# A change to a kernel

A Trainium2 kernel in Tile for eight cores. Each change is traced through the code before it is run; then its result is given, and at the end why.

## The inputs

From the reference program:

~~~python
kernel_name = 'mk_seq_preln_d1_jaxref_r4_1f2186'
~~~

The reference program's inputs, by name, type and shape, before any split over the cores:

~~~text
L0_attn_x: bfloat16 [1, 4096, 512]
L0_attn_A_log: bfloat16 [512, 16]
L0_attn_D: bfloat16 [512]
L0_attn_x_proj_w: bfloat16 [160, 512]
L0_attn_dt_proj_w: bfloat16 [512, 128]
L0_attn_dt_proj_b: bfloat16 [512]
L0_ffn_router_logits: bfloat16 [512, 8]
L0_ffn_gating_einsum: bfloat16 [8, 2, 512, 512]
L0_ffn_linear: bfloat16 [8, 512, 512]
L0_ffn_per_expert_scale: bfloat16 [8]
L0_ffn_router_scale: bfloat16 [512]
~~~

## The kernel

This version passes the check below.

~~~python
import concourse.tile as tile
import concourse.bass as bass
from concourse import mybir
F32 = mybir.dt.float32
BF = mybir.dt.bfloat16
OP = mybir.AluOpType
AF = mybir.ActivationFunctionType
AX = mybir.AxisListType
ET = mybir.EngineType
G = [list(range(8))]
MESH = ("core_a", "core_b", "hbm")
CH = [128, 128, 128, 128]
NC = len(CH)
BASE = [8 * sum(CH[:c]) for c in range(NC)]
def input_shard_spec():
    return {
        "L0_attn_A_log": (MESH, None),
        "L0_ffn_gating_einsum": (MESH, None, None, None),
    }
def kernel(tc, ins, outs):
    nc = tc.nc
    x = ins["L0_attn_x"]
    out = outs[0]
    pid = nc.sync.partition_id()
    dld = [nc.dram_tensor(f"dld{c}", [64, 8, n], F32) for c, n in enumerate(CH)]
    bcd = [nc.dram_tensor(f"bcd{c}", [32, 8, n], F32) for c, n in enumerate(CH)]
    rud = [nc.dram_tensor(f"rud{c}", [128, 8, n], BF) for c, n in enumerate(CH)]
    yrd = [nc.dram_tensor(f"yrd{c}", [n, 8, 64], F32) for c, n in enumerate(CH[:-1])]
    ogd = [nc.dram_tensor(f"ogd{c}", [n, 8, 512], BF) for c, n in enumerate(CH)]
    with tc.sbuf_pool(name="w", bufs=1) as W, tc.sbuf_pool(name="sc", bufs=2) as A:
        early_cm = tc.sbuf_pool(name="early", bufs=1)
        E = early_cm.__enter__()
        xb = W.tile([128, NC, 512], BF, name="xb")
        wx = E.tile([128, 512], BF, name="wx")
        wbc = E.tile([32, 512], BF, name="wbc")
        wdt = E.tile([128, 4, 128], BF, name="wdt")
        brow = W.tile([1, 8, 2, 64], BF, name="brow")
        gl = E.tile([128, 8, 512], BF, name="gl")
        dbc = W.tile([128, 512], BF, name="dbc")
        alog = E.tile([8, 128], BF, name="alog")
        rw = E.tile([128, 4, 8], BF, name="rw")
        rs = E.tile([4, 128], BF, name="rs")
        pes = W.tile([128, 8], BF, name="pes")
        def ldx(c):
            n = CH[c]
            nc.sync.dma_start(out=xb[0:n, c, :], in_=x[0, bass.ds(pid * n + BASE[c], n), :])
        nc.scalar.dma_start(out=wx[:], in_=ins["L0_attn_x_proj_w"][0:128, :])
        nc.scalar.dma_start(out=wdt[:], in_=ins["L0_attn_dt_proj_w"].rearrange("(a p) r -> p a r", p=128))
        ldx(0)
        nc.sync.dma_start(out=wbc[:], in_=ins["L0_attn_x_proj_w"][128:160, :])
        for k in range(2):
            nc.sync.dma_start(out=brow[:, :, k, :], in_=ins["L0_attn_dt_proj_b"].rearrange("(o s d) -> o s d", o=1, s=8))
        nc.sync.dma_start(out=gl[:], in_=ins["L0_ffn_gating_einsum"][0].rearrange("g (a p) f -> p (g a) f", p=128))
        nc.sync.dma_start(out=alog[:], in_=ins["L0_attn_A_log"].rearrange("(j d) n -> j (d n)", j=8))
        nc.sync.dma_start(out=dbc[:], in_=ins["L0_attn_D"][:].partition_broadcast(128))
        for c in range(1, NC):
            ldx(c)
        nc.sync.dma_start(out=rw[:], in_=ins["L0_ffn_router_logits"].rearrange("(a p) e -> p a e", p=128))
        nc.sync.dma_start(out=rs[:], in_=ins["L0_ffn_router_scale"].rearrange("(a p) -> a p", p=128))
        nc.sync.dma_start(out=pes[:], in_=ins["L0_ffn_per_expert_scale"][:].partition_broadcast(128))
        nhalf = W.tile([128, 1], F32, name="nhalf")
        idb = W.tile([128, 128], BF, name="idb")
        idf = W.tile([128, 128], F32, name="idf")
        seld = W.tile([128, 8, 128], BF, name="seld")
        idd = W.tile([128, 2, 128], BF, name="idd")
        sel32 = W.tile([128, 4, 32], F32, name="sel32")
        ones = W.tile([1, 128], BF, name="ones")
        nc.vector.memset(nhalf[:], -0.5)
        nc.vector.memset(ones[:], 1.0)
        kw = dict(allow_small_or_imprecise_dtypes=True)
        it = E.tile([128, 128], F32, name="it")
        nc.gpsimd.iota(it[:], pattern=[[-1, 128]], base=0, channel_multiplier=1, **kw)
        nc.vector.tensor_scalar(idf[:], it[:], 0.0, None, OP.is_equal)
        nc.vector.tensor_copy(idb[:], idf[:])
        it2 = E.tile([128, 2, 2, 64], F32, name="it2")
        nc.gpsimd.iota(it2[:], pattern=[[-64, 2], [0, 2], [-1, 64]], base=0, channel_multiplier=1, **kw)
        nc.vector.tensor_scalar(idd[:], it2[:].rearrange("p a b c -> p a (b c)"), 0.0, None, OP.is_equal)
        def consts():
            t1 = E.tile([128, 1024], BF, name="t1")
            it3 = E.tile([128, 8, 8, 16], BF, name="it3")
            nc.gpsimd.iota(it3[:], pattern=[[-8, 8], [-1, 8], [0, 16]], base=0, channel_multiplier=1, **kw)
            i3 = it3[:].rearrange("p a b c -> p (a b c)")
            nc.vector.tensor_scalar(t1[:], i3, 0.0, None, OP.is_equal)
            nc.vector.scalar_tensor_tensor(seld[:].rearrange("p a b -> p (a b)"), i3, 64.0, t1[:], OP.is_equal, OP.add)
            it5 = E.tile([128, 4, 32], F32, name="it5")
            t2 = E.tile([128, 128], F32, name="t2")
            nc.gpsimd.iota(it5[:], pattern=[[128, 4], [-16, 32]], base=0, channel_multiplier=1, **kw)
            i5 = it5[:].rearrange("p a b -> p (a b)")
            nc.vector.tensor_scalar(t2[:], i5, 0.0, None, OP.is_ge)
            nc.vector.scalar_tensor_tensor(sel32[:].rearrange("p a b -> p (a b)"), i5, 15.0, t2[:], OP.is_le, OP.mult)
        wxT = W.tile([128, 4, 128], BF, name="wxT")
        wbcT = W.tile([128, 4, 32], BF, name="wbcT")
        wdtT = W.tile([128, 8, 2, 64], BF, name="wdtT")
        asc = W.tile([128, 8], F32, name="asc")
        rwf = W.tile([128, 4, 8], F32, name="rwf")
        wg = W.tile([128, 8, 4, 1024], BF, name="wg")
        hlast = W.tile([128, 8], F32, name="hlast")
        yrl = W.tile([128, 8, 64], F32, name="yrl")
        shared = [d[:] for d in dld + bcd + rud + yrd + ogd] + [wg[:].rearrange("p r a h -> p (r a h)"), yrl[:].rearrange("p a b -> p (a b)")]
        cc_cm = tc.collective(replica_groups=G, shared_outs=shared, sems=5 * NC + 4)
        cc = cc_cm.__enter__()
        sems = list(cc.sems)
        def exchange(dst, src, **kw):
            sem = sems.pop()
            inc = cc.remote_dma_broadcast_einops(dst, src, remote_sem=sem, **kw)
            cc.wait_inc(sem, inc, acquire=[dst])
        A2A = dict(rearrange="R P S F -> S P R F")
        AG = dict(repeat="R p f -> S p R f")
        with tc.psum_pool(name="qps", bufs=1) as Q:
            def bank(tag, shape, dt=F32):
                return Q.tile(shape, dt, name=tag, bufs=2)
            xds, recus, BCs = {}, {}, {}
            def prologue(c):
                n = CH[c]
                st = A.tile([128, 6], F32, name="st")
                mv = A.tile([128, 2], F32, name="mv")
                rstd = A.tile([128, 1], F32, name="rstd")
                xc = xb[0:n, c, :]
                nc.vector.bn_stats(st[0:n], xc)
                nc.vector.bn_aggr(mv[0:n], st[0:n])
                nc.vector.tensor_scalar(rstd[0:n], mv[0:n, 1:2], 1e-5, None, OP.add)
                nc.gpsimd.tensor_tensor(rstd[0:n], rstd[0:n], nhalf[0:n], OP.pow)
                yield
                u = A.tile([128, 512], F32, name="u", bufs=1)
                uh = A.tile([128, 512], BF, name="uh", bufs=1)
                ul = A.tile([128, 512], BF, name="ul", bufs=1)
                nc.vector.tensor_scalar(u[0:n], xc, mv[0:n, 0:1], rstd[0:n], OP.subtract, OP.mult)
                nc.scalar.copy(uh[0:n], u[0:n])
                nc.vector.tensor_sub(ul[0:n], u[0:n], uh[0:n])
                xd = A.tile([128, 512], F32, name="xd")
                nc.gpsimd.tensor_mul(xd[0:n], u[0:n], dbc[0:n])
                nc.gpsimd.tensor_add(xd[0:n], xd[0:n], xc)
                xds[c] = xd
                yield
                uT = A.tile([128, 4, 2, n], BF, name="uT", bufs=1)
                for k, src in enumerate((uh, ul)):
                    tp = bank("gp", [128, 4, n], BF)
                    for a in range(4):
                        nc.tensor.transpose(tp[:, a, :], src[0:n, a * 128:(a + 1) * 128], idb[0:n, 0:n])
                    if k:
                        nc.vector.tensor_copy(uT[:, :, k, :], tp[:])
                    else:
                        nc.scalar.copy(uT[:, :, k, :], tp[:])
                yield
                ps_r = bank("up", [128, n])
                ps_b = bank("up", [32, n])
                for dst, w in ((ps_r, wxT), (ps_b, wbcT)):
                    for k in range(2):
                        for a in range(4):
                            nc.tensor.matmul(dst[:], w[:, a, :], uT[:, a, k, :], start=(a + k == 0), stop=(a + k == 4))
                drh = A.tile([128, n], BF, name="drh", bufs=1)
                drl = A.tile([128, n], BF, name="drl", bufs=1)
                nc.scalar.copy(drh[:], ps_r[:])
                nc.vector.tensor_sub(drl[:], ps_r[:], drh[:])
                paybc = A.tile([32, n], F32, name="paybc", bufs=1)
                nc.scalar.copy(paybc[:], ps_b[:])
                yield
                sp = A.tile([128, 8, n], F32, name="sp", bufs=1)
                payu = A.tile([128, 8, n], BF, name="payu", bufs=1)
                for hf in range(2):
                    ps = bank("gp", [128, 4, n])
                    for i in range(4):
                        s = 4 * hf + i
                        nc.tensor.matmul(ps[:, i, :], brow[:, s].rearrange("p a b -> p (a b)"), ones[:, 0:n], start=True, stop=False)
                        lw = wdtT[:, s].rearrange("p a b -> p (a b)")
                        nc.tensor.matmul(ps[:, i, :], lw, drh[:], start=False, stop=False)
                        nc.tensor.matmul(ps[:, i, :], lw, drl[:], start=False, stop=True)
                    nc.scalar.activation(sp[:, 4 * hf:4 * hf + 4, :], ps[:], AF.Softplus)
                for hf in range(2):
                    pu = bank("up", [128, 4, n])
                    for i in range(4):
                        s = 4 * hf + i
                        for k in range(2):
                            nc.tensor.matmul(pu[:, i, :], idd[:, s % 2, :], uT[:, s // 2, k, :], start=(k == 0), stop=(k == 1))
                    sl = slice(4 * hf, 4 * hf + 4)
                    nc.vector.tensor_mul(payu[0:64, sl, :], sp[0:64, sl, :], pu[0:64])
                    nc.vector.tensor_mul(sp[64:128, sl, :], sp[64:128, sl, :], pu[64:128])
                exchange(dld[c][:], sp[0:64], **A2A)
                yield
                nc.scalar.copy(payu[64:128], sp[64:128])
                nc.vector.tensor_sub(payu[64:128], sp[64:128], payu[64:128])
                exchange(bcd[c][:], paybc[:], **AG)
                exchange(rud[c][:], payu[:], **A2A)
                yield
            def ldbc(c):
                T = 8 * CH[c]
                r = []
                recus[c] = A.tile([128, 8, CH[c]], BF, name="recu")
                nc.sync.dma_start(out=recus[c][:], in_=rud[c][:])
                for k in range(2):
                    t = A.tile([128, T], F32, name="Bq" if k == 0 else "Cq")
                    nc.sync.dma_start(out=t[:], in_=bcd[c][16 * k:16 * k + 16].rearrange("p r t -> p (r t)").unsqueeze(0).broadcast_to([8, 16, T]))
                    r.append(t)
                BCs[c] = r
            def wprep():
                tp = bank("gp", [128, 4, 128], BF)
                for a in range(4):
                    nc.tensor.transpose(tp[:, a, :], wx[:, a * 128:(a + 1) * 128], idb[:])
                nc.scalar.copy(wxT[:], tp[:])
                tp = bank("gp", [128, 4, 128], BF)
                for a in range(4):
                    nc.tensor.transpose(tp[:, a, :], wdt[:, a, :], idb[:])
                for k in range(2):
                    nc.vector.tensor_copy(wdtT[:, :, k, :], tp[:].rearrange("p a (s d) -> p (a s) d", s=2))
                tp = bank("up", [128, 4, 32], BF)
                for a in range(4):
                    nc.tensor.transpose(tp[:, a, :], wbc[:, a * 128:(a + 1) * 128], idb[0:32, 0:32])
                nc.scalar.copy(wbcT[:], tp[:])
            def wprep2():
                sm = bank("up", [128, 64], BF)
                nc.tensor.transpose(sm[:, 0:8], alog[:], idb[0:8, 0:8])
                nc.tensor.transpose(sm[:, 32:36], rs[:], idb[0:4, 0:4])
                nc.scalar.activation(asc[:], sm[:, 0:8], AF.Exp)
                nc.vector.tensor_scalar(asc[:], asc[:], -1.0, None, OP.mult)
                rsT = E.tile([128, 4], F32, name="rsT")
                nc.vector.tensor_scalar(rsT[:], sm[:, 32:36], float(512.0 ** -0.5), None, OP.mult)
                for a in range(4):
                    nc.vector.tensor_scalar(rwf[:, a, :], rw[:, a, :], rsT[:, a:a + 1], None, OP.mult)
            wgT = E.tile([128, 4, 1024], BF, name="wgT")
            def wgate(a):
                tpu = Q.tile([128, 2, 512], BF, name="du")
                for m in range(8):
                    nc.tensor.transpose(tpu[:, m // 4, (m % 4) * 128:(m % 4 + 1) * 128], gl[:, m, a * 128:(a + 1) * 128], idb[:])
                nc.vector.tensor_copy(wgT[:, a, :], tpu[:].rearrange("p a b -> p (a b)"))
            def wsend(a):
                exchange(wg[:, :, a, :], wgT[:, a, :], **AG)
            steps = [(c, j) for c in range(NC) for j in range(8)]
            X, Y, DU, yps, yrs = {}, {}, {}, {}, {}
            def ld(s):
                if s >= len(steps):
                    return
                c, j = steps[s]
                T = 8 * CH[c]
                if j == 0:
                    ldbc(c)
                X[s] = A.tile([128, T], F32, name="X", bufs=5)
                nc.sync.dma_start(out=X[s][:], in_=dld[c][8 * j:8 * j + 8].rearrange("p r t -> p (r t)").unsqueeze(1).broadcast_to([8, 16, T]))
            def duB(s):
                if s >= len(steps):
                    return
                c, j = steps[s]
                n = CH[c]
                DU[s] = Q.tile([128, 8 * n], F32, name="du")
                for g in range(2):
                    nc.tensor.matmul(DU[s][:, g * 4 * n:(g + 1) * 4 * n], seld[:, j, :], recus[c][:, 4 * g:4 * g + 4, :], start=True, stop=True)
            def ex(s):
                if s >= len(steps):
                    return
                c, j = steps[s]
                nc.scalar.activation(X[s][:], X[s][:], AF.Exp, scale=asc[:, j:j + 1])
            def db(s):
                if s >= len(steps):
                    return
                c, j = steps[s]
                Y[s] = A.tile([128, 8 * CH[c]], F32, name="Y", bufs=3)
                nc.vector.tensor_mul(Y[s][:], DU[s][:], BCs[c][0][:])
            def sc(s):
                c, j = steps[s]
                T = 8 * CH[c]
                nc.vector.tensor_tensor_scan(Y[s][:], X[s][:], Y[s][:], 0.0 if c == 0 else hlast[:, j:j + 1], OP.mult, OP.add)
                if c < NC - 1:
                    nc.scalar.copy(hlast[:, j:j + 1], Y[s][:, T - 1:T])
            def pm(s):
                c, j = steps[s]
                nc.gpsimd.tensor_mul(X[s][:], Y[s][:], BCs[c][1][:])
            def ns(s):
                if s < 0:
                    return
                c, j = steps[s]
                n = CH[c]
                if j == 0:
                    yps[c] = Q.tile([128, 2, 2 * n], F32, name="y")
                for g in range(4):
                    nc.tensor.matmul(yps[c][32 * g:32 * g + 32, j // 4, :], sel32[:, j % 4, :], X[s][:, g * 2 * n:(g + 1) * 2 * n],
                                     start=(j % 4 == 0), stop=(j % 4 == 3), tile_position=(0, 32 * g), skip_group_check=True)
            M = {}
            def post(c):
                n = CH[c]
                ysb = A.tile([128, 2, 2 * n], F32, name="u2T", bufs=1)
                nc.scalar.copy(ysb[:], yps[c][:])
                yT = bank("gp", [128, 2, 2, 128])
                for jh in range(2):
                    for tb in range(2):
                        nc.tensor.transpose(yT[0:n, jh, tb, :], ysb[:, jh, tb * n:(tb + 1) * n], idf[:])
                yt = A.tile([128, 8, 64], F32, name="yt", bufs=1)
                for jh in range(2):
                    nc.scalar.copy(yt[0:n, :, jh * 32:(jh + 1) * 32].rearrange("p (g t) c -> p t g c", t=2),
                                   yT[0:n, jh].rearrange("p t (g c) -> p t g c", g=4))
                if c < NC - 1:
                    yr = A.tile([128, 8, 64], F32, name="yr", bufs=1)
                    exchange(yrd[c][:], yt[0:n], **A2A)
                    nc.sync.dma_start(out=yr[0:n], in_=yrd[c][:])
                else:
                    yr = yrl
                    exchange(yr[0:n], yt[0:n], **A2A)
                yield
                yield
                x1 = A.tile([128, 512], F32, name="x1")
                st = A.tile([128, 6], F32, name="st")
                mv = A.tile([128, 2], F32, name="mv")
                rstd = A.tile([128, 1], F32, name="rstd")
                r2 = A.tile([128, 1], F32, name="r2")
                nc.vector.tensor_add(x1[0:n], yr[0:n].rearrange("p a b -> p (a b)"), xds[c][0:n])
                nc.vector.bn_stats(st[0:n], x1[0:n])
                nc.vector.bn_aggr(mv[0:n], st[0:n])
                nc.vector.tensor_scalar(rstd[0:n], mv[0:n, 1:2], 1e-5, None, OP.add)
                nc.gpsimd.tensor_tensor(rstd[0:n], rstd[0:n], nhalf[0:n], OP.pow)
                yield
                u2 = A.tile([128, 512], F32, name="u", bufs=1)
                nc.vector.tensor_scalar(u2[0:n], x1[0:n], mv[0:n, 0:1], rstd[0:n], OP.subtract, OP.mult)
                nc.vector.tensor_mul(r2[0:n], mv[0:n, 1:2], rstd[0:n])
                nc.vector.tensor_mul(r2[0:n], r2[0:n], rstd[0:n])
                nc.vector.tensor_scalar(r2[0:n], r2[0:n], 1e-6, None, OP.add)
                nc.gpsimd.tensor_tensor(r2[0:n], r2[0:n], nhalf[0:n], OP.pow)
                tps = bank("gp", [128, 4, n])
                for a in range(4):
                    nc.tensor.transpose(tps[:, a, :], u2[0:n, a * 128:(a + 1) * 128], idf[0:n, 0:n])
                u2T = A.tile([128, 4, n], F32, name="u2T", bufs=1)
                u2b = A.tile([128, 4, n], BF, name="u2b")
                nc.scalar.copy(u2T[:], tps[:])
                nc.scalar.copy(u2b[:], tps[:])
                yield
                lps = bank("up", [128, 8])
                for a in range(4):
                    nc.tensor.matmul(lps[0:n], u2T[:, a, :], rwf[:, a, :], start=(a == 0), stop=(a == 3))
                lg = A.tile([128, 16], F32, name="lg")
                mx = A.tile([128, 8], F32, name="mx")
                nm = A.tile([128, 1], F32, name="nm")
                rep = A.tile([128, 16], F32, name="rep")
                exx = A.tile([128, 8], F32, name="exx")
                wt = A.tile([128, 8], F32, name="wt")
                sm = A.tile([128, 1], F32, name="sm")
                nc.vector.memset(lg[0:n, 8:16], -3e38)
                nc.vector.tensor_scalar(lg[0:n, 0:8], lps[0:n], r2[0:n], None, OP.mult)
                nc.vector.max(mx[0:n], lg[0:n, 0:8])
                nc.vector.tensor_scalar(nm[0:n], mx[0:n, 0:1], -1.0, None, OP.mult)
                nc.vector.memset(mx[0:n, 2:8], -3e38)
                nc.vector.match_replace(rep[0:n], mx[0:n], lg[0:n], 3e38)
                nc.scalar.activation(exx[0:n], lg[0:n, 0:8], AF.Exp, bias=nm[0:n])
                nc.vector.tensor_tensor(wt[0:n], rep[0:n, 0:8], lg[0:n, 0:8], OP.not_equal)
                nc.vector.tensor_mul(wt[0:n], wt[0:n], exx[0:n])
                nc.vector.reduce_sum(sm[0:n], wt[0:n], axis=AX.X)
                nc.vector.reciprocal(sm[0:n], sm[0:n])
                nc.vector.scalar_tensor_tensor(wt[0:n], wt[0:n], sm[0:n], pes[0:n], OP.mult, OP.mult)
                wtp = bank("up", [8, n])
                nc.tensor.transpose(wtp[:], wt[0:n], idf[0:n, 0:n])
                wT = A.tile([8, n], BF, name="wT", bufs=1)
                nc.vector.tensor_copy(wT[:], wtp[:])
                wb = A.tile([128, 8, n], BF, name="wb", bufs=1)
                for hf in range(2):
                    wbp = bank("up", [128, 4, n])
                    for i in range(4):
                        e = 4 * hf + i
                        nc.tensor.matmul(wbp[:, i, :], idb[0:8, e:e + 1].broadcast_to([8, 128]), wT[:], start=True, stop=True)
                    nc.scalar.copy(wb[:, 4 * hf:4 * hf + 4, :], wbp[:])
                M[c] = dict(x1=x1, u2b=u2b, wb=wb)
                experts.extend((c, e) for e in range(8))
                yield
            experts, GU, ACT_ = [], {}, {}
            def uw(k):
                c, e = k
                m = M[c]
                n = CH[c]
                t = A.tile([128, 4, n], BF, name="u2w", bufs=3)
                nc.gpsimd.tensor_mul(t[:], m["u2b"][:], m["wb"][:, e:e + 1, :].broadcast_to([128, 4, n]))
                m[e] = t
            def gu(k):
                c, e = k
                m = M[c]
                n = CH[c]
                gp = bank("gp", [128, 4, n])
                up = bank("up", [128, 4, n])
                for kk, (dst, src) in enumerate(((gp, m["u2b"]), (up, m[e]))):
                    for h in range(4):
                        for a in range(4):
                            o = kk * 512 + h * 128
                            nc.tensor.matmul(dst[:, h, :], wg[:, e, a, o:o + 128], src[:, a, :], start=(a == 0), stop=(a == 3))
                GU[k] = (gp, up)
            def act(k):
                c, e = k
                n = CH[c]
                gp, up = GU.pop(k)
                ge = A.tile([128, 4, n], BF, name="ge")
                ub = A.tile([128, 4, n], BF, name="ub")
                nc.scalar.activation(ge[:], gp[:], AF.Gelu_apprx_tanh)
                nc.scalar.copy(ub[:], up[:])
                ACT_[k] = (ge, ub)
            def mul(k):
                c, e = k
                n = CH[c]
                ge, ub = ACT_.pop(k)
                ac = A.tile([128, 4, n], BF, name="ac")
                nc.vector.tensor_mul(ac[:], ub[:], ge[:])
                ACT_[k] = ac
            def dn(k):
                c, e = k
                n = CH[c]
                ac = ACT_.pop(k)
                if e == 0:
                    M[c]["acc"] = Q.tile([128, 512], F32, name="acc")
                acc = M[c]["acc"]
                for h in range(4):
                    nc.tensor.matmul(acc[0:n], ac[:, h, :], lin[:, e, h, :], start=(e == 0 and h == 0), stop=(e == 7 and h == 3), skip_group_check=True)
                if e == 7:
                    ob = A.tile([128, 512], BF, name="ob", bufs=1)
                    nc.vector.tensor_add(ob[0:n], acc[0:n], M[c]["x1"][0:n])
                    exchange(ogd[c][:], ob[0:n], **AG)
                    nc.sync.dma_start(out=out[0, BASE[c]:BASE[c] + 8 * n, :].rearrange("(r p) f -> p r f", p=n), in_=ogd[c][:])
            p0 = prologue(0)
            next(p0)
            next(p0)
            wprep()
            for _ in p0:
                pass
            consts()
            wprep2()
            for a in range(4):
                wgate(a)
            for a in range(4):
                wsend(a)
            early_cm.__exit__(None, None, None)
            lin_cm = tc.sbuf_pool(name="lin", bufs=1, reuse_waits="tile")
            L = lin_cm.__enter__()
            lin = L.tile([128, 8, 4, 512], BF, name="lin")
            for s in range(3):
                ld(s)
            for e in range(8):
                nc.scalar.dma_start(out=lin[:, e], in_=ins["L0_ffn_linear"][e].rearrange("(a p) f -> p a f", p=128))
            man = tc.manual_schedule(engines={ET.PE, ET.Activation, ET.DVE, ET.Pool, ET.SP})
            man.__enter__()
            tasks = []
            def run_tasks():
                for t in list(tasks):
                    if next(t, "end") == "end":
                        tasks.remove(t)
            ex(0)
            duB(0)
            db(0)
            NS = len(steps)
            pend, cur, s = [], [], 0
            while True:
                scanning = s < NS
                if not scanning and not (tasks or experts or cur or pend):
                    break
                even = s % 2 == 0
                if even:
                    pend, cur = cur, experts[:2]
                    del experts[:2]
                    if scanning:
                        ex(s + 1)
                        ex(s + 2)
                    for k in pend:
                        mul(k)
                    if pend:
                        dn(pend[0])
                    for k in cur:
                        uw(k)
                if not even and len(cur) > 1:
                    gu(cur[1])
                if not even and len(pend) > 1:
                    dn(pend[1])
                if scanning:
                    duB(s + 1)
                    ns(s - 1)
                    sc(s)
                    pm(s)
                    db(s + 1)
                elif s == NS:
                    ns(s - 1)
                if even and cur:
                    gu(cur[0])
                if not even:
                    for k in cur:
                        act(k)
                if s % 8 == 0 and 8 <= s <= NS:
                    tasks.append(post(s // 8 - 1))
                if s % 8 == 0 and s // 8 + 1 < NC and scanning:
                    tasks.append(prologue(s // 8 + 1))
                run_tasks()
                ld(s + 3)
                s += 1
            man.__exit__(None, None, None)
            cc_cm.__exit__(None, None, None)
            lin_cm.__exit__(None, None, None)
~~~

## The check

Each version is built for the chip and then run in the instruction-level simulator with its race detector on. The run must end, and the outputs must be finite and agree with the reference within bounds. A version can fail by a data race, a semaphore race, a deadlock, NaN or inf, wrong values, a read of memory that it has not written, or a refusal by the build. The simulator fills memory that was never written with NaN and refuses most reads of bytes that still belong to an earlier tile. Tile gives a tile its slot at its first write; tiles of one tag take their slots in the order in which the code first writes them, while other ready work may be reordered; a deadlock over slots is found when the kernel is built.

## Change 1, to the kernel above

~~~diff
--- before.py
+++ after.py
@@ -34,7 +34,7 @@
         wx = E.tile([128, 512], BF, name="wx")
         wbc = E.tile([32, 512], BF, name="wbc")
         wdt = E.tile([128, 4, 128], BF, name="wdt")
-        brow = W.tile([1, 8, 2, 64], BF, name="brow")
+        bt = W.tile([8, 2, 64], BF, name="bt")
         gl = E.tile([128, 8, 512], BF, name="gl")
         dbc = W.tile([128, 512], BF, name="dbc")
         alog = E.tile([8, 128], BF, name="alog")
@@ -49,7 +49,7 @@
         ldx(0)
         nc.sync.dma_start(out=wbc[:], in_=ins["L0_attn_x_proj_w"][128:160, :])
         for k in range(2):
-            nc.sync.dma_start(out=brow[:, :, k, :], in_=ins["L0_attn_dt_proj_b"].rearrange("(o s d) -> o s d", o=1, s=8))
+            nc.sync.dma_start(out=bt[:, k, :], in_=ins["L0_attn_dt_proj_b"].rearrange("(s d) -> s d", s=8))
         nc.sync.dma_start(out=gl[:], in_=ins["L0_ffn_gating_einsum"][0].rearrange("g (a p) f -> p (g a) f", p=128))
         nc.sync.dma_start(out=alog[:], in_=ins["L0_attn_A_log"].rearrange("(j d) n -> j (d n)", j=8))
         nc.sync.dma_start(out=dbc[:], in_=ins["L0_attn_D"][:].partition_broadcast(128))
@@ -64,9 +64,7 @@
         seld = W.tile([128, 8, 128], BF, name="seld")
         idd = W.tile([128, 2, 128], BF, name="idd")
         sel32 = W.tile([128, 4, 32], F32, name="sel32")
-        ones = W.tile([1, 128], BF, name="ones")
         nc.vector.memset(nhalf[:], -0.5)
-        nc.vector.memset(ones[:], 1.0)
         kw = dict(allow_small_or_imprecise_dtypes=True)
         it = E.tile([128, 128], F32, name="it")
         nc.gpsimd.iota(it[:], pattern=[[-1, 128]], base=0, channel_multiplier=1, **kw)
@@ -95,8 +93,9 @@
         rwf = W.tile([128, 4, 8], F32, name="rwf")
         wg = W.tile([128, 8, 4, 1024], BF, name="wg")
         hlast = W.tile([128, 8], F32, name="hlast")
+        recu0 = A.tile([128, 8, CH[0]], BF, name="recu")
         yrl = W.tile([128, 8, 64], F32, name="yrl")
-        shared = [d[:] for d in dld + bcd + rud + yrd + ogd] + [wg[:].rearrange("p r a h -> p (r a h)"), yrl[:].rearrange("p a b -> p (a b)")]
+        shared = [d[:] for d in dld + bcd + rud + yrd + ogd] + [wg[:].rearrange("p r a h -> p (r a h)"), recu0[:].rearrange("p a b -> p (a b)"), yrl[:].rearrange("p a b -> p (a b)")]
         cc_cm = tc.collective(replica_groups=G, shared_outs=shared, sems=5 * NC + 4)
         cc = cc_cm.__enter__()
         sems = list(cc.sems)
@@ -108,7 +107,7 @@
         AG = dict(repeat="R p f -> S p R f")
         with tc.psum_pool(name="qps", bufs=1) as Q:
             def bank(tag, shape, dt=F32):
-                return Q.tile(shape, dt, name=tag, bufs=2)
+                return Q.tile(shape, dt, name=tag, bufs=2 if tag == "gp" else 1)
             xds, recus, BCs = {}, {}, {}
             def prologue(c):
                 n = CH[c]
@@ -120,54 +119,57 @@
                 nc.vector.bn_aggr(mv[0:n], st[0:n])
                 nc.vector.tensor_scalar(rstd[0:n], mv[0:n, 1:2], 1e-5, None, OP.add)
                 nc.gpsimd.tensor_tensor(rstd[0:n], rstd[0:n], nhalf[0:n], OP.pow)
-                yield
+                yield 1
                 u = A.tile([128, 512], F32, name="u", bufs=1)
                 uh = A.tile([128, 512], BF, name="uh", bufs=1)
                 ul = A.tile([128, 512], BF, name="ul", bufs=1)
                 nc.vector.tensor_scalar(u[0:n], xc, mv[0:n, 0:1], rstd[0:n], OP.subtract, OP.mult)
                 nc.scalar.copy(uh[0:n], u[0:n])
+                yield 1
                 nc.vector.tensor_sub(ul[0:n], u[0:n], uh[0:n])
+                uT = A.tile([128, 4, 2, n], BF, name="uT", bufs=1)
+                for k, src in enumerate((uh, ul)):
+                    tp = bank(("tk", "gp")[c == 0], [128, 4, n], BF)
+                    for a in range(4):
+                        nc.tensor.transpose(tp[:, a, :], src[0:n, a * 128:(a + 1) * 128], idb[0:n, 0:n])
+                    nc.scalar.copy(uT[:, :, k, :], tp[:])
+                    if k == 0:
+                        yield 1
                 xd = A.tile([128, 512], F32, name="xd")
                 nc.gpsimd.tensor_mul(xd[0:n], u[0:n], dbc[0:n])
                 nc.gpsimd.tensor_add(xd[0:n], xd[0:n], xc)
                 xds[c] = xd
-                yield
-                uT = A.tile([128, 4, 2, n], BF, name="uT", bufs=1)
-                for k, src in enumerate((uh, ul)):
-                    tp = bank("gp", [128, 4, n], BF)
-                    for a in range(4):
-                        nc.tensor.transpose(tp[:, a, :], src[0:n, a * 128:(a + 1) * 128], idb[0:n, 0:n])
-                    if k:
-                        nc.vector.tensor_copy(uT[:, :, k, :], tp[:])
-                    else:
-                        nc.scalar.copy(uT[:, :, k, :], tp[:])
-                yield
-                ps_r = bank("up", [128, n])
-                ps_b = bank("up", [32, n])
-                for dst, w in ((ps_r, wxT), (ps_b, wbcT)):
+                yield 1
+                def proj(dst, w):
                     for k in range(2):
                         for a in range(4):
                             nc.tensor.matmul(dst[:], w[:, a, :], uT[:, a, k, :], start=(a + k == 0), stop=(a + k == 4))
+                ps_r = bank(("tk", "gp")[c == 0], [128, n])
+                proj(ps_r, wxT)
                 drh = A.tile([128, n], BF, name="drh", bufs=1)
                 drl = A.tile([128, n], BF, name="drl", bufs=1)
                 nc.scalar.copy(drh[:], ps_r[:])
                 nc.vector.tensor_sub(drl[:], ps_r[:], drh[:])
+                ps_b = bank(("tk", "gp")[c == 0], [32, n])
+                proj(ps_b, wbcT)
                 paybc = A.tile([32, n], F32, name="paybc", bufs=1)
                 nc.scalar.copy(paybc[:], ps_b[:])
-                yield
+                exchange(bcd[c][:], paybc[:], **AG)
+                yield "exp"
                 sp = A.tile([128, 8, n], F32, name="sp", bufs=1)
                 payu = A.tile([128, 8, n], BF, name="payu", bufs=1)
                 for hf in range(2):
-                    ps = bank("gp", [128, 4, n])
+                    ps = bank(("tk", "gp")[c == 0], [128, 4, n])
                     for i in range(4):
                         s = 4 * hf + i
-                        nc.tensor.matmul(ps[:, i, :], brow[:, s].rearrange("p a b -> p (a b)"), ones[:, 0:n], start=True, stop=False)
+                        nc.tensor.matmul(ps[:, i, :], bt[:].rearrange("p a b -> p (a b)"), idb[0:8, s:s + 1].broadcast_to([8, n]), start=True, stop=False)
                         lw = wdtT[:, s].rearrange("p a b -> p (a b)")
                         nc.tensor.matmul(ps[:, i, :], lw, drh[:], start=False, stop=False)
                         nc.tensor.matmul(ps[:, i, :], lw, drl[:], start=False, stop=True)
                     nc.scalar.activation(sp[:, 4 * hf:4 * hf + 4, :], ps[:], AF.Softplus)
+                yield 1
                 for hf in range(2):
-                    pu = bank("up", [128, 4, n])
+                    pu = bank(("tk", "gp")[c == 0], [128, 4, n])
                     for i in range(4):
                         s = 4 * hf + i
                         for k in range(2):
@@ -175,18 +177,27 @@
                     sl = slice(4 * hf, 4 * hf + 4)
                     nc.vector.tensor_mul(payu[0:64, sl, :], sp[0:64, sl, :], pu[0:64])
                     nc.vector.tensor_mul(sp[64:128, sl, :], sp[64:128, sl, :], pu[64:128])
-                exchange(dld[c][:], sp[0:64], **A2A)
-                yield
-                nc.scalar.copy(payu[64:128], sp[64:128])
-                nc.vector.tensor_sub(payu[64:128], sp[64:128], payu[64:128])
-                exchange(bcd[c][:], paybc[:], **AG)
-                exchange(rud[c][:], payu[:], **A2A)
-                yield
+                    nc.scalar.copy(payu[64:128, sl, :], sp[64:128, sl, :])
+                    if hf == 0:
+                        exchange(dld[c][:], sp[0:64], **A2A)
+                yield 1
+                for hf in range(2):
+                    sl = slice(4 * hf, 4 * hf + 4)
+                    nc.vector.tensor_sub(payu[64:128, sl, :], sp[64:128, sl, :], payu[64:128, sl, :])
+                if c == 0:
+                    exchange(recu0[:], payu[:], **A2A)
+                else:
+                    exchange(rud[c][:], payu[:], **A2A)
+                yield 4
+                ldbc(c)
             def ldbc(c):
                 T = 8 * CH[c]
                 r = []
-                recus[c] = A.tile([128, 8, CH[c]], BF, name="recu")
-                nc.sync.dma_start(out=recus[c][:], in_=rud[c][:])
+                if c == 0:
+                    recus[c] = recu0
+                else:
+                    recus[c] = A.tile([128, 8, CH[c]], BF, name="recu")
+                    nc.sync.dma_start(out=recus[c][:], in_=rud[c][:])
                 for k in range(2):
                     t = A.tile([128, T], F32, name="Bq" if k == 0 else "Cq")
                     nc.sync.dma_start(out=t[:], in_=bcd[c][16 * k:16 * k + 16].rearrange("p r t -> p (r t)").unsqueeze(0).broadcast_to([8, 16, T]))
@@ -231,8 +242,6 @@
                     return
                 c, j = steps[s]
                 T = 8 * CH[c]
-                if j == 0:
-                    ldbc(c)
                 X[s] = A.tile([128, T], F32, name="X", bufs=5)
                 nc.sync.dma_start(out=X[s][:], in_=dld[c][8 * j:8 * j + 8].rearrange("p r t -> p (r t)").unsqueeze(1).broadcast_to([8, 16, T]))
             def duB(s):
@@ -258,6 +267,11 @@
                 c, j = steps[s]
                 T = 8 * CH[c]
                 nc.vector.tensor_tensor_scan(Y[s][:], X[s][:], Y[s][:], 0.0 if c == 0 else hlast[:, j:j + 1], OP.mult, OP.add)
+            def hl(s):
+                if s < 0:
+                    return
+                c, j = steps[s]
+                T = 8 * CH[c]
                 if c < NC - 1:
                     nc.scalar.copy(hlast[:, j:j + 1], Y[s][:, T - 1:T])
             def pm(s):
@@ -278,7 +292,8 @@
                 n = CH[c]
                 ysb = A.tile([128, 2, 2 * n], F32, name="u2T", bufs=1)
                 nc.scalar.copy(ysb[:], yps[c][:])
-                yT = bank("gp", [128, 2, 2, 128])
+                yield 1
+                yT = bank("tk", [128, 2, 2, 128])
                 for jh in range(2):
                     for tb in range(2):
                         nc.tensor.transpose(yT[0:n, jh, tb, :], ysb[:, jh, tb * n:(tb + 1) * n], idf[:])
@@ -289,12 +304,12 @@
                 if c < NC - 1:
                     yr = A.tile([128, 8, 64], F32, name="yr", bufs=1)
                     exchange(yrd[c][:], yt[0:n], **A2A)
+                    yield 3
                     nc.sync.dma_start(out=yr[0:n], in_=yrd[c][:])
                 else:
                     yr = yrl
                     exchange(yr[0:n], yt[0:n], **A2A)
-                yield
-                yield
+                yield 2
                 x1 = A.tile([128, 512], F32, name="x1")
                 st = A.tile([128, 6], F32, name="st")
                 mv = A.tile([128, 2], F32, name="mv")
@@ -305,22 +320,22 @@
                 nc.vector.bn_aggr(mv[0:n], st[0:n])
                 nc.vector.tensor_scalar(rstd[0:n], mv[0:n, 1:2], 1e-5, None, OP.add)
                 nc.gpsimd.tensor_tensor(rstd[0:n], rstd[0:n], nhalf[0:n], OP.pow)
-                yield
-                u2 = A.tile([128, 512], F32, name="u", bufs=1)
+                yield 1
+                u2 = A.tile([128, 512], F32, name="u2", bufs=1)
                 nc.vector.tensor_scalar(u2[0:n], x1[0:n], mv[0:n, 0:1], rstd[0:n], OP.subtract, OP.mult)
                 nc.vector.tensor_mul(r2[0:n], mv[0:n, 1:2], rstd[0:n])
                 nc.vector.tensor_mul(r2[0:n], r2[0:n], rstd[0:n])
                 nc.vector.tensor_scalar(r2[0:n], r2[0:n], 1e-6, None, OP.add)
                 nc.gpsimd.tensor_tensor(r2[0:n], r2[0:n], nhalf[0:n], OP.pow)
-                tps = bank("gp", [128, 4, n])
+                tps = bank("tk", [128, 4, n])
                 for a in range(4):
                     nc.tensor.transpose(tps[:, a, :], u2[0:n, a * 128:(a + 1) * 128], idf[0:n, 0:n])
                 u2T = A.tile([128, 4, n], F32, name="u2T", bufs=1)
                 u2b = A.tile([128, 4, n], BF, name="u2b")
                 nc.scalar.copy(u2T[:], tps[:])
                 nc.scalar.copy(u2b[:], tps[:])
-                yield
-                lps = bank("up", [128, 8])
+                yield "exp"
+                lps = bank("tk", [128, 8])
                 for a in range(4):
                     nc.tensor.matmul(lps[0:n], u2T[:, a, :], rwf[:, a, :], start=(a == 0), stop=(a == 3))
                 lg = A.tile([128, 16], F32, name="lg")
@@ -337,31 +352,32 @@
                 nc.vector.memset(mx[0:n, 2:8], -3e38)
                 nc.vector.match_replace(rep[0:n], mx[0:n], lg[0:n], 3e38)
                 nc.scalar.activation(exx[0:n], lg[0:n, 0:8], AF.Exp, bias=nm[0:n])
+                yield 1
                 nc.vector.tensor_tensor(wt[0:n], rep[0:n, 0:8], lg[0:n, 0:8], OP.not_equal)
                 nc.vector.tensor_mul(wt[0:n], wt[0:n], exx[0:n])
                 nc.vector.reduce_sum(sm[0:n], wt[0:n], axis=AX.X)
                 nc.vector.reciprocal(sm[0:n], sm[0:n])
                 nc.vector.scalar_tensor_tensor(wt[0:n], wt[0:n], sm[0:n], pes[0:n], OP.mult, OP.mult)
-                wtp = bank("up", [8, n])
+                wtp = bank("tk", [8, n])
                 nc.tensor.transpose(wtp[:], wt[0:n], idf[0:n, 0:n])
                 wT = A.tile([8, n], BF, name="wT", bufs=1)
                 nc.vector.tensor_copy(wT[:], wtp[:])
-                wb = A.tile([128, 8, n], BF, name="wb", bufs=1)
+                yield 1
+                wb = A.tile([128, 8, n], BF, name="wb")
                 for hf in range(2):
-                    wbp = bank("up", [128, 4, n])
+                    wbp = bank("tk", [128, 4, n])
                     for i in range(4):
                         e = 4 * hf + i
                         nc.tensor.matmul(wbp[:, i, :], idb[0:8, e:e + 1].broadcast_to([8, 128]), wT[:], start=True, stop=True)
                     nc.scalar.copy(wb[:, 4 * hf:4 * hf + 4, :], wbp[:])
                 M[c] = dict(x1=x1, u2b=u2b, wb=wb)
                 experts.extend((c, e) for e in range(8))
-                yield
             experts, GU, ACT_ = [], {}, {}
             def uw(k):
                 c, e = k
                 m = M[c]
                 n = CH[c]
-                t = A.tile([128, 4, n], BF, name="u2w", bufs=3)
+                t = A.tile([128, 4, n], BF, name="u2w", bufs=2)
                 nc.gpsimd.tensor_mul(t[:], m["u2b"][:], m["wb"][:, e:e + 1, :].broadcast_to([128, 4, n]))
                 m[e] = t
             def gu(k):
@@ -375,15 +391,15 @@
                         for a in range(4):
                             o = kk * 512 + h * 128
                             nc.tensor.matmul(dst[:, h, :], wg[:, e, a, o:o + 128], src[:, a, :], start=(a == 0), stop=(a == 3))
-                GU[k] = (gp, up)
+                ub = A.tile([128, 4, n], BF, name="ub")
+                nc.scalar.copy(ub[:], up[:])
+                GU[k] = (gp, ub)
             def act(k):
                 c, e = k
                 n = CH[c]
-                gp, up = GU.pop(k)
+                gp, ub = GU.pop(k)
                 ge = A.tile([128, 4, n], BF, name="ge")
-                ub = A.tile([128, 4, n], BF, name="ub")
                 nc.scalar.activation(ge[:], gp[:], AF.Gelu_apprx_tanh)
-                nc.scalar.copy(ub[:], up[:])
                 ACT_[k] = (ge, ub)
             def mul(k):
                 c, e = k
@@ -402,9 +418,14 @@
                 for h in range(4):
                     nc.tensor.matmul(acc[0:n], ac[:, h, :], lin[:, e, h, :], start=(e == 0 and h == 0), stop=(e == 7 and h == 3), skip_group_check=True)
                 if e == 7:
+                    tasks.append(fin(c))
+            def fin(c):
+                    n = CH[c]
+                    acc = M[c]["acc"]
                     ob = A.tile([128, 512], BF, name="ob", bufs=1)
                     nc.vector.tensor_add(ob[0:n], acc[0:n], M[c]["x1"][0:n])
                     exchange(ogd[c][:], ob[0:n], **AG)
+                    yield 4
                     nc.sync.dma_start(out=out[0, BASE[c]:BASE[c] + 8 * n, :].rearrange("(r p) f -> p r f", p=n), in_=ogd[c][:])
             p0 = prologue(0)
             next(p0)
@@ -416,69 +437,109 @@
             wprep2()
             for a in range(4):
                 wgate(a)
-            for a in range(4):
-                wsend(a)
-            early_cm.__exit__(None, None, None)
-            lin_cm = tc.sbuf_pool(name="lin", bufs=1, reuse_waits="tile")
-            L = lin_cm.__enter__()
-            lin = L.tile([128, 8, 4, 512], BF, name="lin")
             for s in range(3):
                 ld(s)
-            for e in range(8):
-                nc.scalar.dma_start(out=lin[:, e], in_=ins["L0_ffn_linear"][e].rearrange("(a p) f -> p a f", p=128))
             man = tc.manual_schedule(engines={ET.PE, ET.Activation, ET.DVE, ET.Pool, ET.SP})
             man.__enter__()
-            tasks = []
-            def run_tasks():
+            tasks, idle, done = [], {}, []
+            def point(exp=False):
                 for t in list(tasks):
-                    if next(t, "end") == "end":
+                    w = idle.get(id(t), 0)
+                    if w == "exp":
+                        if not exp:
+                            continue
+                    elif w > 1:
+                        idle[id(t)] = w - 1
+                        continue
+                    w = next(t, "end")
+                    if w == "end":
                         tasks.remove(t)
+                        idle.pop(id(t), None)
+                        done.append(t)
+                    else:
+                        idle[id(t)] = w
             ex(0)
             duB(0)
             db(0)
             NS = len(steps)
-            pend, cur, s = [], [], 0
-            while True:
-                scanning = s < NS
-                if not scanning and not (tasks or experts or cur or pend):
-                    break
+            pend, cur = [], []
+            for s in range(NS):
                 even = s % 2 == 0
+                if s % 8 == (1 if s >= 8 else 0) and s // 8 + 1 < NC:
+                    tasks.append(prologue(s // 8 + 1))
                 if even:
                     pend, cur = cur, experts[:2]
                     del experts[:2]
-                    if scanning:
-                        ex(s + 1)
-                        ex(s + 2)
-                    for k in pend:
-                        mul(k)
+                    for k in cur:
+                        if k[1] not in M[k[0]]:
+                            uw(k)
+                    ex(s + 1)
                     if pend:
                         dn(pend[0])
-                    for k in cur:
+                elif len(cur) > 1:
+                    gu(cur[1])
+                point()
+                if not even and cur:
+                    act(cur[0])
+                duB(s + 1)
+                ns(s - 1)
+                if s % 8 == 0 and s >= 8:
+                    tasks.append(post(s // 8 - 1))
+                sc(s)
+                if even and len(pend) > 1:
+                    mul(pend[1])
+                hl(s - 1)
+                pm(s)
+                if even:
+                    ex(s + 2)
+                point(even)
+                db(s + 1)
+                if even:
+                    if cur:
+                        gu(cur[0])
+                else:
+                    if len(pend) > 1:
+                        dn(pend[1])
+                    if len(cur) > 1:
+                        act(cur[1])
+                    if cur:
+                        mul(cur[0])
+                point()
+                if 1 <= s <= 4:
+                    wsend(s - 1)
+                if s == 5:
+                    early_cm.__exit__(None, None, None)
+                    lin_cm = tc.sbuf_pool(name="lin", bufs=1, reuse_waits="tile")
+                    L = lin_cm.__enter__()
+                    lin = L.tile([128, 8, 4, 512], BF, name="lin")
+                if 5 <= s <= 12:
+                    e = s - 5
+                    nc.sync.dma_start(out=lin[:, e], in_=ins["L0_ffn_linear"][e].rearrange("(a p) f -> p a f", p=128))
+                ld(s + 3)
+            hl(NS - 1)
+            ns(NS - 1)
+            tasks.append(post(NC - 1))
+            if len(pend) > 1 and NS % 2:
+                dn(pend[1])
+            if len(cur) > 1:
+                mul(cur[1])
+            prev = cur
+            while experts or prev or tasks:
+                if experts:
+                    k = experts.pop(0)
+                    if k[1] not in M[k[0]]:
                         uw(k)
-                if not even and len(cur) > 1:
-                    gu(cur[1])
-                if not even and len(pend) > 1:
-                    dn(pend[1])
-                if scanning:
-                    duB(s + 1)
-                    ns(s - 1)
-                    sc(s)
-                    pm(s)
-                    db(s + 1)
-                elif s == NS:
-                    ns(s - 1)
-                if even and cur:
-                    gu(cur[0])
-                if not even:
-                    for k in cur:
-                        act(k)
-                if s % 8 == 0 and 8 <= s <= NS:
-                    tasks.append(post(s // 8 - 1))
-                if s % 8 == 0 and s // 8 + 1 < NC and scanning:
-                    tasks.append(prologue(s // 8 + 1))
-                run_tasks()
-                ld(s + 3)
-                s += 1
+                    gu(k)
+                    if experts:
+                        uw(experts[0])
+                    act(k)
+                    mul(k)
+                    prev.append(k)
+                    if len(prev) > 1:
+                        dn(prev.pop(0))
+                elif prev:
+                    dn(prev.pop(0))
+                point(True)
             man.__exit__(None, None, None)
             cc_cm.__exit__(None, None, None)
             lin_cm.__exit__(None, None, None)
~~~

### Trace

1. The hunks in order.
- `brow` and `ones` go; `bt` [8,2,64] enters W with two DMAs.
- `recu0`, tag "recu" in pool A, joins `shared`.
- `bank`: "gp" has 2 bufs, any other tag 1; a new tag "tk" appears.
- `prologue` is cut by numbered yields, uses "gp" for c==0 and "tk" otherwise, has a new bias matmul, splits the payu work by halves, and ends in `ldbc(c)`.
- `ld` drops `ldbc`; `hl` is split from `sc`; `post` is re-cut with tags "tk" and "u2".
- `wb` has 2 bufs, `u2w` 2; the `ub` copy moves into `gu`; `fin` is a task.
- The driver gets `point`, `wsend` at s=1..4, `lin` at s=5..12, and a new tail loop.

2. PSUM. Is there room? gp 2, up 1, tk 1, du [128,1024] F32 2 banks, y 1, acc 1: 8 banks, exactly the eight the Trainium skill's PSUM page gives.

3. SBUF. `brow` −2048, `ones` −256, `bt` +256, `u2` +2048, `wb` +2048, `u2w` −1024: +1024 B, and the kernel is nearly full, so it is added up with small tiles at 32 B. W: xb 4096, bt 256, dbc 1024, pes and nhalf 64, idb 256, idf 512, seld 2048, idd 512, sel32 512, wxT 1024, wbcT 256, wdtT 2048, asc 32, rwf 128, wg 65536, hlast 32, yrl 2048 = 80384. A: recu 4096, st/mv/rstd 192, u 2048, uh+ul 2048, xd 4096, uT 2048, drh+drl 512, paybc 512, sp 4096, payu 2048, Bq+Cq 16384, X 20480, Y 12288, u2T+yt+yr 6144, x1 4096, r2 64, u2 2048, u2b 2048, router smalls 576, wT 256, wb 4096, u2w+ge+ub+ac 8192, ob 1024 = 99392. With lin 32768: 212544. The SBUF page's 224−16 KiB is 212992. It fits, by a few hundred bytes.

4. Bias. `bt[:].rearrange(...)` is [8,128], row s holding the bias slice twice. The moving operand `idb[0:8, s:s+1].broadcast_to([8, n])` is column s of the identity, so the product is row s at every t: the old value. `bt` is filled by its two DMAs before its read.

5. Semaphores. Pops: bcd, dld, rud or recu0 give 3×4; yrd/yrl 4; ogd 4; wsend 4: 24 = `5 * NC + 4`.

6. Does `exchange(dld[c][:], sp[0:64])` at hf==0 send unfinished data? Both Softplus halves precede the loop, and only `sp[64:128]` is rewritten. Closed. Each payu low half is copied after its multiply and subtracted later: same value.

7. Do `ldbc` and dld come in time? Points per step are A, B, C; B passes exp on even s. c=1, added at s=0: 0A stats, 0B u, 0C, 1A xd, 1B proj and bcd, "exp" until 2B, 2C dld, 3A recu data, yield 4 skips 3B, 3C, 4A, and `ldbc(1)` runs at 4B. `ld(8)` is at s=5, `duB(8)` at s=7. c=2, added at s=9: 10B proj, 12B Softplus, 12C dld, 13A rud, 14B ldbc; `ld(16)` comes at the end of s=13, `duB(16)` at 15. c=3 is 8 later. Every DRAM read follows its exchange.

8. recu slots. `recu0`, recus[1], then recus[2] in recu0's slot at 14B. The last reader of recu0 is duB(7) at s=6, and the remote writes are closed by `cc.wait_inc(sem, inc, acquire=[dst])` at 3 ... for chunk 0 this lies before the loop altogether. Whether the collective keeps a shared tile until its exit is not in the printed lines. The printed accesses give no later use.

9. xd has 2 slots. post(0): 8B ysb, 8C exchange, 9C yr load, 10B the add that reads xd[0]. prologue(2) writes xd[2] at 10A, earlier in code. Is that a cycle? Pool waits there for DVE's add. DVE before that add has scan(10), fed by db(10) and ex(10) of earlier steps, and yr, loaded by SP at 9C after an exchange issued at 8C. None needs Pool beyond the xd multiply, so DVE reaches the add and Pool resumes. The earlier code also wrote xd[2] at s=9 and read xd[0] at s=10, so per-engine order admits it.

10. "tk" with one buffer: tp, ps_r, ps_b, ps, pu, yT, tps, lps, wtp, wbp are each fully read before the next yield or the next tk tile; ps_r's last reader, `drl`, precedes ps_b. "up": `ub` is copied inside `gu`. "gp": cur[0] and cur[1] hold two, both freed by act on the odd step before the next `gu`.

11. Experts. c=0 enters at 13A; cur at 14, 16, 18, 20; dn of e7 at s=23, fin(0) reads acc at 23C, and dn of (1,0) writes acc[1] at 24. c=1 runs 22..28, fin(1) at 31C. x1[2] is written at 26B after fin(0). wb[2] at 29A and u2b[2] at 26C follow gu of (0,7) at 21. Closed.

12. Scan. `hl(s-1)` follows `sc(s)`; Y[s+1] takes Y[s-2]'s slot, released by hl(s-2) and pm(s-2) in step s−1 or before. `sc(8)` reads hlast 0, written at s=1. X[s+3] takes X[s-2]'s slot, read by ns(s-2) at s−1. y: ysb reads yps[0] at 8B, ns(8) writes at s=9.

13. Tail. After s=31 cur is (2,0),(2,1), neither through dn. `mul` of (2,2) needs a third "ac" slot before `dn((2,0))` in code. PE has gu(2,2) and then dn(2,0); gu needs free gp and up and Pool's uw, and dn needs ac(2,0) and acc after fin(1), all earlier. PE does not wait on that multiply, so no cycle forms. Middle trip, (2,4): its ub waits for mul(2,2), which waits for dn(2,0), already behind. End: dn(2,7) at trip 8, then fin(2) and post(3)'s last part give the c=3 experts; `tasks` keeps the loop going until fin(3) stores.

14. lin. `wsend(3)` at s=4, E closed at s=5, lin DMAs on SP at 5..12 with tile reuse waits; first use is dn at s=16. wg's sends are acquired before gu at s=14.

15. Forecast: no fault follows from the printed lines. The riskiest new access is the remote write into `recu0`, whose slot later serves recus[2]; `cc.wait_inc(sem, inc, acquire=[dst])` and the last read by duB(7) close it. A shared tile held to the collective's end, and the few hundred bytes of spare space, remain as residual risk.

Verdict before the run: it passes the check (chance of passing: 73 in 100).

### Result

The version passed the check.

## Why change 1 passed

A near version deadlocked:

~~~text
concourse.bass_interp.DeadlockException: Deadlock detected!
Tile up_1555 (needed by I-1556, InstMatmult from kernel.py::369) is waiting for a slot of tag 'up' (without tag= or offset=, a tile's tag is its name) of pool 'qps' (bufs=2); all of that tag's slots are held by up_1450, up_1521.
Tile X_1663 (needed by I-1664, InstDMACopy from kernel.py::244) is waiting for a slot of tag 'X' (without tag= or offset=, a tile's tag is its name) of pool 'sc' (bufs=5); all of that tag's slots are held by X_1192, X_1312, X_1374, X_1518, X_1597.
If the tiles on a line above must be live at the same time, raise bufs= for their tag or give some of them another tag.
[cut]
~~~

From that version to this one (the hunks that bear on the fault; 12 others are left out):

~~~diff
--- before.py
+++ after.py
@@ -108,5 +108,5 @@
         with tc.psum_pool(name="qps", bufs=1) as Q:
             def bank(tag, shape, dt=F32):
-                return Q.tile(shape, dt, name=tag, bufs=2)
+                return Q.tile(shape, dt, name=tag, bufs=2 if tag == "gp" else 1)
             xds, recus, BCs = {}, {}, {}
             def prologue(c):
@@ -357,12 +359,12 @@
                 nc.vector.reciprocal(sm[0:n], sm[0:n])
                 nc.vector.scalar_tensor_tensor(wt[0:n], wt[0:n], sm[0:n], pes[0:n], OP.mult, OP.mult)
-                wtp = bank("up", [8, n])
+                wtp = bank("tk", [8, n])
                 nc.tensor.transpose(wtp[:], wt[0:n], idf[0:n, 0:n])
                 wT = A.tile([8, n], BF, name="wT", bufs=1)
                 nc.vector.tensor_copy(wT[:], wtp[:])
                 yield 1
-                wb = A.tile([128, 8, n], BF, name="wb", bufs=1)
+                wb = A.tile([128, 8, n], BF, name="wb")
                 for hf in range(2):
-                    wbp = bank("up", [128, 4, n])
+                    wbp = bank("tk", [128, 4, n])
                     for i in range(4):
                         e = 4 * hf + i
@@ -390,13 +392,13 @@
                             o = kk * 512 + h * 128
                             nc.tensor.matmul(dst[:, h, :], wg[:, e, a, o:o + 128], src[:, a, :], start=(a == 0), stop=(a == 3))
-                GU[k] = (gp, up)
+                ub = A.tile([128, 4, n], BF, name="ub")
+                nc.scalar.copy(ub[:], up[:])
+                GU[k] = (gp, ub)
             def act(k):
                 c, e = k
                 n = CH[c]
-                gp, up = GU.pop(k)
+                gp, ub = GU.pop(k)
                 ge = A.tile([128, 4, n], BF, name="ge")
-                ub = A.tile([128, 4, n], BF, name="ub")
                 nc.scalar.activation(ge[:], gp[:], AF.Gelu_apprx_tanh)
-                nc.scalar.copy(ub[:], up[:])
                 ACT_[k] = (ge, ub)
             def mul(k):
~~~

The delicate spot is the first `point()` of an odd step: it runs after `gu(cur[1])` and before `act(cur[0])`, inside a `manual_schedule`.

By the code's counts `post(1)` reaches its `wbp` part at the first point of s=21. Experts (0,6), filled at the end of s=20, and (0,7), filled at the start of s=21, are then still to be activated.

In the near version `wbp` took tag "up" with two slots, and `GU[k] = (gp, up)` kept both until `act`. Activation's order placed the `wb` copy before `act(cur[0])`, so PE waited for a slot that only a later Activation instruction frees. The message names 'up' (bufs=2) held by up_1450 and up_1521; counting from the hunk header, its line 369 is the `wbp` matmul. The two holders are likely the pair (0,6), (0,7). The X line likely follows, since `ns` on the stalled PE frees X.

Here `nc.scalar.copy(ub[:], up[:])` sits in `gu`, ahead of that point, and `wbp` uses "tk". The one-buffer "up" is emptied before `act`.

The parent kernel ran `run_tasks()` once, near the end of each step: on odd steps after both `act` calls, and on even steps, such as s=20 where its `wbp` of `post(1)` falls, with only the one "up" tile of `gu(cur[0])` held, which left the second slot free. The rule, slots plus fixed engine order, comes from the code and the message.

On a chip. No chip run of this version is shown, and a pass in the simulator leaves that open.

The trace in hindsight. The forecast was right. Step 10 decided it: "`ub` is copied inside `gu`", with every "tk" tile read before the next one. It did not walk s=21, where `wbp` falls between `gu(cur[1])` and `act(cur[0])`, the place the near version stopped.

The byte total of 212544 and the 24 semaphores recount. Step 8 rested on unprinted collective behaviour; the pass settles, for the build and simulator, that `recu0` may share the "recu" slots and that the few hundred spare bytes suffice. The cycles doubted in steps 9 and 13 do not form.

To carry over. When work is re-interleaved under a manual schedule, list at each insertion point which slots of a shared PSUM tag are held, and, where none is left free, check that an instruction freeing one of them comes earlier in its engine's order than any copy of the newly requested tile.
